# A change to a kernel

A Trainium2 kernel in raw Bass. Each change is traced through the code before it is run; then its result is given, and at the end why.

## The inputs

From the reference program:

~~~python
kernel_name = 'mk_decoder_postln_d4_seqx_r4_2c54ce'
~~~

The reference program's inputs, by name, type and shape:

~~~text
x: float32 [8, 256, 256]
ctx_1024: float32 [8, 120, 256]
fside_SxS2_0: float32 [256, 120]
mask_BxSxS2_ik1: int32 [8, 256, 120]
mask_BxS2_if0: int32 [8, 120]
L0_attn_Wq: float32 [256, 256]
L0_attn_bq: float32 [256]
L0_attn_Wk: float32 [256, 256]
L0_attn_bk: float32 [256]
L0_attn_Wv: float32 [256, 256]
L0_attn_bv: float32 [256]
L0_attn_Wo: float32 [256, 256]
L0_attn_bo: float32 [256]
L0_xattn_Wq: float32 [256, 256]
L0_xattn_bq: float32 [256]
L0_xattn_Wk: float32 [256, 256]
L0_xattn_bk: float32 [256]
L0_xattn_Wv: float32 [256, 256]
L0_xattn_bv: float32 [256]
L0_ffn_Wg: float32 [256, 8]
L0_ffn_W_in: float32 [8, 256, 1024]
L0_ffn_W_out: float32 [8, 512, 256]
L1_attn_w_lqkv: float32 [128, 384]
L1_attn_b_lqkv: float32 [384]
L1_attn_w_gqkv: float32 [128, 384]
L1_attn_b_gqkv: float32 [384]
L1_attn_w_comp: float32 [1024, 256]
L1_attn_b_comp: float32 [256]
L1_attn_w_lproj: float32 [128, 128]
L1_attn_b_lproj: float32 [128]
L1_attn_w_gproj: float32 [128, 128]
L1_attn_b_gproj: float32 [128]
L1_attn_w_gate: float32 [256, 2]
L1_attn_b_gate: float32 [2]
L1_xattn_WQ: float32 [16, 256, 16]
L1_xattn_WK: float32 [16, 256, 16]
L1_xattn_WV: float32 [16, 256, 16]
L1_xattn_WO: float32 [256, 256]
L1_ffn_weight: float32 [256, 256]
L1_ffn_bias: float32 [256]
L2_attn_proj_w: float32 [256, 768]
L2_attn_proj_b: float32 [768]
L2_attn_filter_time: float32 [2, 1, 512, 256]
L2_xattn_Wq: float32 [256, 256]
L2_xattn_bq: float32 [256]
L2_xattn_Wk: float32 [256, 256]
L2_xattn_bk: float32 [256]
L2_xattn_Wv: float32 [256, 256]
L2_xattn_bv: float32 [256]
L2_xattn_random_weights: float32 [256, 256]
L2_xattn_random_bias: float32 [256]
L2_ffn_router_W: float32 [256, 15]
L2_ffn_router_b: float32 [15]
L2_ffn_sW1: float32 [256, 256]
L2_ffn_sb1: float32 [256]
L2_ffn_sW2: float32 [256, 256]
L2_ffn_sb2: float32 [256]
L2_ffn_eW1: float32 [15, 256, 256]
L2_ffn_eb1: float32 [15, 256]
L2_ffn_eW2: float32 [15, 256, 256]
L2_ffn_eb2: float32 [15, 256]
L3_attn_Wq: float32 [256, 256]
L3_attn_bq: float32 [256]
L3_attn_Wk: float32 [256, 256]
L3_attn_bk: float32 [256]
L3_attn_Wv: float32 [256, 2048]
L3_attn_bv: float32 [2048]
L3_attn_gamma: float32 [256]
L3_attn_beta: float32 [256]
L3_xattn_Wq: float32 [256, 256]
L3_xattn_Wk: float32 [256, 256]
L3_xattn_Wv: float32 [256, 256]
L3_xattn_gq: float32 [16]
L3_xattn_bq: float32 [16]
L3_xattn_gk: float32 [16]
L3_xattn_bk: float32 [16]
L3_xattn_Wp: float32 [256, 256]
L3_xattn_bp: float32 [256]
L3_ffn_wqkv: float32 [2, 256, 1536]
L3_ffn_q_scale: float32 [2, 64]
L3_ffn_k_scale: float32 [2, 64]
L3_ffn_wo: float32 [2, 512, 256]
L3_ffn_ln_g: float32 [2, 256]
L3_ffn_ln_b: float32 [2, 256]
L3_ffn_w1: float32 [2, 256, 1364]
L3_ffn_b1: float32 [2, 1364]
L3_ffn_w2: float32 [2, 682, 256]
L3_ffn_b2: float32 [2, 256]
~~~

## The kernel

This version passes the check below. Parts that the changes do not touch are left out, as marked.

~~~python
from contextlib import ExitStack, contextmanager
import numpy as np
import concourse.bass as bass
from concourse import mybir
F32 = mybir.dt.float32
BF16 = mybir.dt.bfloat16
I32 = mybir.dt.int32
U32 = mybir.dt.uint32
ALU = mybir.AluOpType
ACT = mybir.ActivationFunctionType
AX = mybir.AxisListType
P = 128
B, L, D = 8, 256, 256
LC = 120
T = B * L
TILES = T // P
GROUP = 2 * L
GROUPS = T // GROUP
# ... lines 19 to 457 left out
def run_late(nc, K, t, body, bank, make_r=None, load=lambda sp, g: None):
# ... lines 459 to 461 left out
    with nc.Fori(0, GROUPS - 1) as g:
        body(g + 1, late_tail(nc, K, t, g, bank, make_r, load))
    last = late_tail(nc, K, t, GROUPS - 1, bank, make_r, load)
# ... lines 465 to 486 left out
def tail_tensor(nc, pe, K, t, before=0, bank=0):
# ... lines 488 to 499 left out
def tail_scalar(nc, a, K, t, g, before=0, round=0, bank=0):
# ... lines 501 to 673 left out
def at_step(t, every, count):
    return t // every if t >= 0 and t % every == 0 and t // every < count else None
# ... lines 676 to 760 left out
    STEPS = QUADS * (B - 1) + BACK + 8
# ... lines 762 to 1097 left out
    STEPS = B + 5
# ... lines 1099 to 1225 left out
def mixture_top2(nc, K):
# ... lines 1227 to 1259 left out
    STEPS = HT * (GROUPED + 2)
# ... lines 1261 to 1263 left out
    with turn(nc, K) as block:
# ... lines 1265 to 1317 left out
        def _(pe):
# ... lines 1319 to 1356 left out
            for g in range(GROUPS):
# ... lines 1358 to 1423 left out
        def _(v):
# ... lines 1425 to 1431 left out
            logits = K.bank[1][:, :].rearrange("p (j g e) -> p g j e", j=GT, g=GROUPS)[:, :, :, 0:E]
            by_group = lambda x: x.rearrange("p (g j) e -> p g j e", g=GROUPS)
            then(nc.vector.tensor_reduce(top.rearrange("p (g j) -> p g j", g=GROUPS), logits, AX.X, ALU.max))
            nc.vector.tensor_tensor(by_group(prob), logits,
                                    top.rearrange("p (g j) -> p g j", g=GROUPS).unsqueeze(3).broadcast_to(
                                        [P, GROUPS, GT, E]), ALU.subtract).then_inc(S.max_done, 1)
# ... lines 1438 to 1473 left out
            far = float(2 * E * CAPACITY)
            then(nc.vector.tensor_scalar(none, none, -far, far, ALU.mult, ALU.add))
            then(nc.vector.tensor_tensor(place, place, none, ALU.add))
            then(nc.vector.scalar_tensor_tensor(out=place, in0=by_rank(wheref), scalar=float(CAPACITY), in1=place,
                                                op0=ALU.mult, op1=ALU.add))
            then(nc.vector.tensor_scalar(high, place, 1.0 / P, 0.5 / P - 0.5, ALU.mult, ALU.add))
            then(nc.vector.tensor_scalar(high, high, ROUND, None, ALU.add))
            then(nc.vector.tensor_scalar(high, high, ROUND, None, ALU.subtract))
            then(nc.vector.scalar_tensor_tensor(out=low, in0=high, scalar=-float(P), in1=place, op0=ALU.mult, op1=ALU.add))
            wide = [P, TOP * TILES, SLOTS]
            of = lambda x: x.rearrange("p c i -> p (c i)").unsqueeze(2)
            each = entries.rearrange("p c i n s -> p (c i) n s")
            then(nc.vector.tensor_tensor(in_high.rearrange("p c i s -> p (c i) s"), numbers.unsqueeze(1).broadcast_to(wide),
                                         of(high).broadcast_to(wide), ALU.is_equal))
            for n, value in enumerate((serial, share)):
                ins = nc.vector.tensor_tensor(each[:, :, n, :], in_high.rearrange("p c i s -> p (c i) s"),
                                              of(value).broadcast_to(wide), ALU.mult)
            ins.then_inc(entries_done, 1)
            for c in range(TOP):
                for i in range(0, TILES, 4):
                    nc.vector.tensor_tensor(in_low[:, c, i:i + 4, :], lanes.unsqueeze(1).broadcast_to([P, 4, P]),
                                            low[:, c, i:i + 4].unsqueeze(2).broadcast_to([P, 4, P]), ALU.is_equal
                                            ).then_inc(low_done, 1)
            v.wait_ge(S.aux_done, 4)
            then(nc.vector.tensor_copy(listed.rearrange("p n s -> p (n s)"), K.bank[5][:, 0:2 * SLOTS]))
            entry, number = listed[:, 0, :], gates
            then(nc.vector.tensor_scalar(number, entry, 0.5, -0.75, ALU.mult, ALU.add))
            then(nc.vector.tensor_scalar(number, number, ROUND, None, ALU.add))
            then(nc.vector.tensor_scalar(number, number, ROUND, 0.0, ALU.subtract, ALU.max))
            nc.vector.tensor_copy(token, number).then_inc(tokens_listed, 1)
            v.wait_ge(tokens_listed, 1)
            then(nc.vector.tensor_scalar(number, entry, 0.5, FAR, ALU.is_lt, ALU.mult))
            then(nc.vector.scalar_tensor_tensor(out=number, in0=entry, scalar=-1.0, in1=number, op0=ALU.add, op1=ALU.add))
            nc.vector.tensor_copy(back, number).then_inc(backs_listed, 1)
            def store_inner(q, m):
                n, at = PARTS[q][2] * P, HT * q + m
                v.wait_ge(S.gelu_done, at + 1)
                if m == 0 and q >= 2:
                    v.wait_ge(S.out_done, tiles_before[q - 1])
                nc.vector.tensor_tensor(hT[:, q % 2, m, 0:n], K.bank[2 * (at % 2) + 1][:, 0:n], gelu[:, at % 2, 0:n],
                                        ALU.mult).then_inc(S.inner_stored, 1)
            def store_out(j):
                v.wait_ge(S.out_done, j + 1)
                if j >= RING:
                    v.wait_ge(K.sent_top2[j % RING], 16 * (j // RING))
                nc.vector.tensor_scalar(y[:, j % RING, :], K.bank[4 + j % 2][:, 0:D], listed[:, 1, j:j + 1], None,
                                        ALU.mult).then_inc(S.out_stored, 1)
            def add_back(b):
                x2 = K.x_tok[:, 2 * b:2 * b + 2, :]
                v.wait_ge(S.back_summed, b + 1)
                nc.vector.tensor_tensor(x2, x2, K.bank[b % 4][:, :].rearrange("p (i d) -> p i d", i=2), ALU.add
                                        ).then_inc(S.residual_done, 1)
            for t in range(STEPS):
                q, m = divmod(t, HT)
                if q < GROUPED:
                    store_inner(q, m)
                if 1 <= q <= GROUPED and m < PARTS[q - 1][2]:
                    store_out(tiles_before[q - 1] + m)
            for b in range(B + 1):
                if b < B:
                    add_back(b)
                    batch_statistics(nc, v, K, tail, b)
                if b:
                    batch_normalise(nc, v, K, tail, b - 1)
def causal_masks(nc, p, K, masks):
    for m, _ in masks:
        nc.gpsimd.memset(m, 0.0).then_inc(K.S.pool_step, 1)
    p.wait_ge(K.S.pool_step, len(masks))
    for m, kind in masks:
        sign = -1 if kind == "recent" else 1
        ins = nc.gpsimd.affine_select(out=m, in_=m, compare_op=ALU.is_ge, fill=MASKED, base=0,
                                      pattern=[[-sign, P]], channel_multiplier=sign)
        ins.then_inc(K.S.pool_step, 1)
    p.wait_ge(K.S.pool_step, 2 * len(masks))
    for m, kind in masks:
        if kind == "paired":
            nc.gpsimd.affine_select(out=m[:, 0:P // 2], in_=m[:, 0:P // 2], compare_op=ALU.is_gt, fill=MASKED,
                                    base=P // 2, pattern=[[0, P // 2]], channel_multiplier=-1)
def local_global_attention(nc, K):
    W, S, A = weights_of(K, 3), K.S, Arena(K)
# ... lines 1554 to 1560 stand in the diff
    vh, gvh = A(2, 2, H, 32), A(H, 32)
    probs, probsT = A(3, 2, 3 * P), A(2, 2, 3 * P)
    low, outT, o, den = A(2, 2, 2), A(2, L), A(2, 2, P), A(2, 2, 4)
    oT, ogT = A(2, L), A(P, 4)
    both, junk = A(2, 2, D), A(D)
    logit, top, gate, total = A(GT, 2), A(GT), A(GT, 2), A(GT)
    hide, parity, qk_bias = A(4 * P), A(2), A(6)
    tail = tail_buffers2(A)
    def batch_of_unit(u):
        g, r = divmod(u, SPAN)
        return 2 * g + r // 4 if r < 8 else None
    def blocks(u):
        if batch_of_unit(u) is None:
            return ((0, 0, P, 3 * P),)
        return ((0, 0, P, 0), (1, P, 2 * P, P))
    def heads(u):
        m = u % 4
        return [4 * (m // 2) + m % 2 + 2 * s for s in range(2)]
    def units_through(b):
        return SPAN * (b // 2) + 4 * (b % 2) + 4
    def locals_in(e):
        return e - e // 3
    with turn(nc, K) as block:
        @block.sync
        def _(sp):
            follow_weights(sp, K, 3)
            fill = K.rows_in.rearrange("(n p) c -> p n c", p=P)
            for k in range(KT):
                sp.dma_start(fill[:, :, k * P:(k + 1) * P], K.ident[:].unsqueeze(1).broadcast_to([P, 62, P])
                             ).then_inc(K.rows_cleared, 16)
            sp.dma_start(fill[:, :, D:D + 2], K.blank[:].unsqueeze(1).broadcast_to([P, 62, 2])
                         ).then_inc(K.rows_cleared, 16)
        @block.gpsimd
        def _(p):
            nc.gpsimd.memset(vh, 0.0).then_inc(S.masks_done, 1)
            nc.gpsimd.memset(hide, 0.0).then_inc(S.masks_done, 1)
            nc.gpsimd.memset(gvh, 0.0).then_inc(S.masks_done, 1)
            p.wait_ge(S.masks_done, 3)
            nc.gpsimd.memset(vh[:, :, :, :, HD:HD + 1], 1.0)
            nc.gpsimd.memset(gvh[:, :, HD:HD + 1], 1.0)
            for at in (0, 2 * P, 3 * P):
                ins = nc.gpsimd.affine_select(out=hide[:, at:at + P], in_=hide[:, at:at + P], compare_op=ALU.is_ge,
                                              fill=-MASKED, base=0, pattern=[[-1, P]], channel_multiplier=1)
            ins.then_inc(S.masks_done, 1)
            p.wait_ge(S.masks_done, 4)
            paired = hide[:, 3 * P:3 * P + P // 2]
            nc.gpsimd.affine_select(out=paired, in_=paired, compare_op=ALU.is_gt, fill=-MASKED, base=P // 2,
                                    pattern=[[0, P // 2]], channel_multiplier=-1).then_inc(S.masks_done, 1)
            for b in range(B):
                batch_power(nc, p, K, tail, b)
        @block.tensor
        def _(pe):
            def project_qk(b):
                if b == 0:
                    weights_are_in(pe, K, 3)
                x = K.x_feat[:, 0, b * L:(b + 1) * L]
                if b % 2 == 0 and b:
                    pe.wait_ge(S.gk_stored, b // 2)
                if b % 2:
                    pe.wait_ge(S.k_stored, b)
                mm(nc, K.bank[YA][:, 0:L], [(W["lq"][:, 0, :], x)])
                mm(nc, K.bank[YA][:, L:2 * L], [(W["lk"][:, 0, :], x)]).then_inc(S.qk_done, 1)
            def project_v(b):
                if b % 2:
                    pe.wait_ge(S.v_stored, b)
                elif b == 2:
                    pe.wait_ge(S.gv_stored, 1)
                elif b:
                    pe.wait_ge(S.y_added, b - 2)
                for i in range(2):
                    ins = mm(nc, K.bank[YV][:, i * P:(i + 1) * P],
                             [(K.x_feat[:, 0, (2 * b + i) * P:(2 * b + i + 1) * P], W["lv"][:, 0, :])])
                ins.then_inc(S.v_done, 1)
            def compress(g):
                if g:
                    pe.wait_ge(S.cg_stored, g)
                if g >= 2:
                    pe.wait_ge(S.xT_stored, 2 * (g - 1))
                mm(nc, K.bank[YX][:, 0:P],
                   [(W["comp"][:, 2 * r + k, :], K.x_feat[:, k, g * GROUP:(g + 1) * GROUP].rearrange(
# ... lines 1641 to 1649 left out
            def scores(u):
                b = batch_of_unit(u)
                if b is None:
                    pe.wait_ge(S.gk_stored, u // SPAN + 1)
# ... lines 1654 to 1674 left out
                        e = (u - 4) // 4
                        pe.wait_ge((S.back0_stored, S.back1_stored)[s], locals_in(e) if s else e)
                    for c in range(1 if batch_of_unit(u) is None else 3):
                        ins = nc.tensor.transpose(K.bank[TB[s]][:, c * P:(c + 1) * P],
                                                  probs[:, u % 3, s, c * P:(c + 1) * P], K.ident[:])
                    ins.then_inc(S.probsT_done, 1)
            def products(u):
                b = batch_of_unit(u)
                pe.wait_ge(S.pair0_stored, u + 1)
                pe.wait_ge(S.pair1_stored, u + 1)
                if b is None:
                    pe.wait_ge(S.gv_stored, u // SPAN + 1)
                elif u % 4 == 0:
                    pe.wait_ge(S.v_stored, b + 1)
                if u >= 2 and u % 2 == 0:
                    pe.wait_ge(S.outT_stored, u // 2)
                for i in range(1 if b is None else 2):
                    for s, h in enumerate(heads(u)):
                        rows = slice(32 * (h % 4), 32 * (h % 4) + 32)
                        if b is None:
                            ins = nc.tensor.matmul(K.bank[X][rows, 0:P], gvh[:, h, :], probsT[:, u % 2, s, 0:P],
                                                   start=True, stop=True)
                        else:
                            ins = nc.tensor.matmul(K.bank[X][rows, i * P:L], vh[:, b % 2, i, h, :],
                                                   probsT[:, u % 2, s, 2 * i * P:(2 + i) * P],
                                                   start=i == 0, stop=i == 1)
                ins.then_inc(S.out_done, 1)
            def turn_out(n):
                pe.wait_ge(S.outT_stored, n + 1)
                pe.wait_ge(S.side_added, min(2 * n + 5, UNITS))
                if n:
                    pe.wait_ge(S.out_stored, n)
                for i in range(1 if batch_of_unit(2 * n) is None else 2):
                    ins = nc.tensor.transpose(K.bank[SM[i]][:, 3 * P:4 * P], outT[:, n % 2, i * P:(i + 1) * P],
                                              K.ident[:])
                ins.then_inc(S.out_turned, 1)
            def turn_back(e):
                pe.wait_ge(S.out_stored, 2 * e + 2)
                pe.wait_ge(S.pair0_stored, min(4 * e + 7, UNITS))
                pe.wait_ge(S.pair1_stored, min(4 * e + 7, UNITS))
                if e:
                    pe.wait_ge(S.back0_stored, e)
                    pe.wait_ge(S.back1_stored, locals_in(e))
                for i in range(1 if e % 3 == 2 else 2):
                    ins = nc.tensor.transpose(K.bank[TB[i]][:, 3 * P:4 * P], o[:, e % 2, i, :], K.ident[:])
                ins.then_inc(S.oT_done, 1)
            def output(b):
                g = b // 2
                pe.wait_ge(S.back0_stored, 3 * g + 3)
                pe.wait_ge(S.back1_stored, 2 * g + 2)
                if b % 2:
                    pe.wait_ge(S.y_added, b)
                elif g < GROUPS - 1:
                    pe.wait_ge(S.gv_stored, g + 2)
                else:
                    pe.wait_ge(S.y_added, b)
                repeated = ogT.rearrange("p c r -> p (c r)")
                for i in range(2):
                    mm(nc, K.bank[YV][:, i * D:i * D + P], [(oT[:, b % 2, i * P:(i + 1) * P], W["lproj"][:, 0, :])])
                    at = (2 * (b % 2) + i) * P
                    ins = mm(nc, K.bank[YV][:, i * D + P:(i + 1) * D], [(repeated[:, at:at + P], W["gproj"][:, 0, :])])
                ins.then_inc(S.y_done, 1)
            def turn_x(b):
                pe.wait_ge(S.cg_stored, min(b // 2 + 2, GROUPS))
                if b:
                    pe.wait_ge(S.xT_stored, b)
                batch_turn(nc, pe, K, b, YX)
            for t in range(STEPS):
                keep_busy(nc, K, K.bank[X], {0: 4, 4: 5}.get(t, 0))
                if (n := at_step(t - LEAD - 5, 2, QUADS)) is not None:
                    turn_out(n)
                for i in range(2):
                    if (g := at_step(t - 4 * i, SPAN, GROUPS)) is not None:
                        project_qk(2 * g + i)
                if (u := at_step(t - LEAD, 1, UNITS)) is not None:
                    scores(u)
                if (e := at_step(t - LEAD - 8, 4, EVENTS)) is not None:
                    turn_back(e)
                if (g := at_step(t - 8, SPAN, GROUPS)) is not None:
                    project_global(g)
# ... lines 1755 to 1761 stand in the diff
                        project_v(2 * g + i)
                for i in range(2):
                    if (g := at_step(t - 22 - i, SPAN, GROUPS)) is not None:
                        output(2 * g + i)
                if (u := at_step(t - LEAD - 2, 1, UNITS)) is not None:
                    products(u)
                if (u := at_step(t - LEAD - 1, 1, UNITS)) is not None:
                    turn_probs(u)
        @block.scalar
        def _(a):
            def store_qk(b):
                if b == 0:
                    weights_are_in(a, K, 3)
                    a.wait_ge(S.tables_done, 2)
                a.wait_ge(S.qk_done, b + 1)
                if b >= 2:
                    a.wait_ge(S.scores_done, units_through(b - 2))
                nc.scalar.activation(qT[:, b % 2, :], K.bank[YA][:, 0:L], ACT.Identity, bias=qk_bias[:, 0:1],
                                     scale=-HD ** -0.5)
                for s in range(2):
                    ins = nc.scalar.activation(kz[:, b % 2, s, :], K.bank[YA][:, L:2 * L], ACT.Identity,
                                               bias=qk_bias[:, 1 + s:2 + s], scale=parity[:, s:s + 1])
                ins.then_inc(S.k_stored, 1)
            def store_compressed(g):
                a.wait_ge(S.cg_done, g + 1)
                if g:
                    a.wait_ge(S.gv_done, g)
                nc.scalar.activation(cg, K.bank[YX][:, 0:P], ACT.Identity, bias=W["bcomp"][:, 0, :]
                                     ).then_inc(S.cg_stored, 1)
            def store_global(g):
                a.wait_ge(S.gk_done, g + 1)
                if g:
                    a.wait_ge(S.scores_done, SPAN * g)
                nc.scalar.activation(gq, K.bank[YA][:, 0:P], ACT.Identity, bias=qk_bias[:, 3:4], scale=-HD ** -0.5)
                for s in range(2):
                    ins = nc.scalar.activation(gkz[:, s, :], K.bank[YA][:, P:2 * P], ACT.Identity,
                                               bias=qk_bias[:, 4 + s:5 + s], scale=parity[:, s:s + 1])
                ins.then_inc(S.gk_stored, 1)
            def exps(u):
                a.wait_ge(S.side_added, u + 1)
                for s in range(2):
                    for i, at, width, _ in blocks(u):
                        p = probs[:, u % 3, s, at:at + width]
                        ins = nc.scalar.activation(p, p, ACT.Exp, bias=low[:, u % 2, i, s:s + 1], scale=-1.0)
                ins.then_inc(S.probs_done, 1)
            def store_probs(u):
                w = P if batch_of_unit(u) is None else 3 * P
                a.wait_ge(S.probsT_done, 2 * u + 1)
                if u >= 2:
                    a.wait_ge(S.out_done, u - 1)
                nc.scalar.copy(probsT[:, u % 2, 0, 0:w], K.bank[TB[0]][:, 0:w]).then_inc(S.pair0_stored, 1)
            def store_out(n):
                w = P if batch_of_unit(2 * n) is None else L
                a.wait_ge(S.out_done, 2 * n + 2)
                if n >= 2:
                    a.wait_ge(S.out_turned, n - 1)
                nc.scalar.copy(outT[:, n % 2, 0:w], K.bank[X][:, 0:w]).then_inc(S.outT_stored, 1)
            def store_back(e):
                g, r = divmod(e, 3)
                a.wait_ge(S.oT_done, e + 1)
                turned = K.bank[TB[0]][:, 3 * P:4 * P]
                if g:
                    a.wait_ge(S.y_done, 2 * g if r == 2 else 2 * g - 1 + r)
                if r == 2:
                    nc.scalar.copy(ogT, spread(turned, 4)).then_inc(S.back0_stored, 1)
                else:
                    nc.scalar.copy(oT[:, r, 0:P], turned).then_inc(S.back0_stored, 1)
            def gates(g):
                a.wait_ge(S.gate_done, g + 1)
                if g:
                    a.wait_ge(S.residual_done, 2 * g)
# ... lines 1833 to 1839 stand in the diff
                for i in range(2):
                    if (g := at_step(t - 4 * i, SPAN, GROUPS)) is not None:
                        store_qk(2 * g + i)
                if (n := at_step(t - LEAD - 3, 2, QUADS)) is not None:
                    store_out(n)
                if (u := at_step(t - LEAD - 1, 1, UNITS)) is not None:
                    store_probs(u)
                if (g := at_step(t - 24, SPAN, GROUPS)) is not None:
                    gates(g)
                if (e := at_step(t - LEAD - 8, 4, EVENTS)) is not None:
                    store_back(e)
                if (u := at_step(t - LEAD, 1, UNITS)) is not None:
                    exps(u)
                if (g := at_step(t - 6, SPAN, GROUPS)) is not None:
                    store_compressed(g)
        @block.vector
        def _(v):
            then = Chain(v, S.vector_step)
            weights_are_in(v, K, 3)
            nc.vector.tensor_reduce(parity, K.head_mask[:].rearrange("p (h s) -> p s h", s=2), AX.X, ALU.add
                                    ).then_inc(S.tables_done, 1)
            for n, name in ((0, "blq"), (3, "bgq")):
                nc.vector.tensor_scalar(qk_bias[:, n:n + 1], W[name][:, 0, :], -HD ** -0.5, None, ALU.mult)
            v.wait_ge(S.tables_done, 1)
            for n, name in ((1, "blk"), (4, "bgk")):
                ins = nc.vector.tensor_scalar(qk_bias[:, n:n + 2], parity, W[name][:, 0, 0:1], None, ALU.mult)
            ins.then_inc(S.tables_done, 1)
            def store_v(b):
                v.wait_ge(S.v_done, b + 1)
                if b == 0:
                    v.wait_ge(S.masks_done, 5)
                if b >= 2:
                    v.wait_ge(S.out_done, units_through(b - 2))
                nc.vector.tensor_tensor(vh[:, b % 2, :, :, 0:HD],
                                        K.bank[YV][:, 0:L].rearrange("p (i h d) -> p i h d", i=2, h=H),
                                        W["blv"].rearrange("p i (h d) -> p i h d", h=H).broadcast_to([P, 2, H, HD]),
                                        ALU.add).then_inc(S.v_stored, 1)
            def store_gv(g):
                v.wait_ge(S.gv_done, g + 1)
                if g:
                    v.wait_ge(S.out_done, SPAN * g)
                nc.vector.tensor_tensor(gvh[:, :, 0:HD], K.bank[YV][:, 0:P].rearrange("p (h d) -> p h d", h=H),
                                        W["bgv"][:, 0, :].rearrange("p (h d) -> p h d", h=H), ALU.add
                                        ).then_inc(S.gv_stored, 1)
            def lows(u):
                v.wait_ge(S.scores_done, u + 1)
                if u >= 3:
                    v.wait_ge(S.probsT_done, 2 * (u - 2))
                if u >= 2:
                    v.wait_ge(S.probs_done, u - 1)
                for s in range(2):
                    for i, at, width, mask in blocks(u):
                        ins = nc.vector.tensor_tensor_reduce(probs[:, u % 3, s, at:at + width],
                                                             K.bank[SM[s]][:, at:at + width], hide[:, mask:mask + width],
                                                             1.0, 3e38, ALU.add, ALU.min, low[:, u % 2, i, s:s + 1])
                ins.then_inc(S.side_added, 1)
            def store_probs(u):
                w = P if batch_of_unit(u) is None else 3 * P
                v.wait_ge(S.probsT_done, 2 * u + 2)
                if u >= 2:
                    v.wait_ge(S.out_done, u - 1)
                nc.vector.tensor_copy(probsT[:, u % 2, 1, 0:w], K.bank[TB[1]][:, 0:w]).then_inc(S.pair1_stored, 1)
            def normalise(n):
                tiles = 1 if batch_of_unit(2 * n) is None else 2
                e, half = divmod(n, 2)
                v.wait_ge(S.out_turned, n + 1)
                if n:
                    v.wait_ge(S.out_stored, n)
                if half == 0 and e >= 2:
                    v.wait_ge(S.oT_done, e - 1)
                turned = [K.bank[SM[i]][:, 3 * P:4 * P].rearrange("p (h d) -> p h d", h=4) for i in range(tiles)]
                for i in range(tiles):
                    ins = nc.vector.reciprocal(den[:, n % 2, i, :], turned[i][:, :, HD])
                ins.then_inc(S.sums_done, 1)
                v.wait_ge(S.sums_done, n + 1)
                for i in range(tiles):
                    ins = nc.vector.tensor_tensor(
                        o[:, e % 2, i, half * 64:half * 64 + 64].rearrange("p (h d) -> p h d", h=4),
                        turned[i][:, :, 0:HD], spread(den[:, n % 2, i, :], HD), ALU.mult)
                ins.then_inc(S.out_stored, 1)
            def store_back(e):
                v.wait_ge(S.oT_done, e + 1)
                g, r = divmod(e, 3)
                if g:
                    v.wait_ge(S.y_done, 2 * g - 1 + r)
                nc.vector.tensor_copy(oT[:, r, P:2 * P], K.bank[TB[1]][:, 3 * P:4 * P]).then_inc(S.back1_stored, 1)
            def gate_logits(b):
                g, i = divmod(b, 2)
                v.wait_ge(S.y_done, b + 1)
                if b >= 2:
                    v.wait_ge(S.residual_done, b - 1)
                nc.vector.tensor_tensor(both[:, i, :, :], K.bank[YV][:, :].rearrange("p (i d) -> p i d", i=2),
                                        W["bproj"].broadcast_to([P, 2, D]), ALU.add).then_inc(S.y_added, 1)
                v.wait_ge(S.y_added, b + 1)
                if g:
                    v.wait_ge(S.hid_done, g)
                for n in range(2):
                    for c in range(2):
                        then(nc.vector.tensor_tensor_reduce(junk, both[:, i, n, :], W["wgate"][:, 0, c * D:(c + 1) * D],
                                                            1.0, 0.0, ALU.mult, ALU.add, logit[:, 2 * i + n, c:c + 1]))
            def gate_tops(g):
                then(nc.vector.tensor_tensor(logit, logit, W["bgate"].broadcast_to([P, GT, 2]), ALU.add))
                then(nc.vector.tensor_reduce(top, logit, AX.X, ALU.max))
                nc.vector.tensor_tensor(logit, logit, spread(top, 2), ALU.subtract).then_inc(S.gate_done, 1)
            def gate_shares(g):
                v.wait_ge(S.hid_done, g + 1)
                then(nc.vector.tensor_reduce(total, gate, AX.X, ALU.add))
                then(nc.vector.reciprocal(total, total))
                then(nc.vector.tensor_tensor(gate, gate, spread(total, 2), ALU.mult))
            def residual(b):
                for n in range(2):
                    for c in range(2):
                        x = K.x_tok[:, 2 * b + n, c * P:(c + 1) * P]
                        i = 2 * (b % 2) + n
                        ins = nc.vector.scalar_tensor_tensor(out=x, in0=both[:, b % 2, n, c * P:(c + 1) * P],
                                                             scalar=gate[:, i, c:c + 1], in1=x, op0=ALU.mult, op1=ALU.add)
                ins.then_inc(S.residual_done, 1)
            for t in range(STEPS):
                if (u := at_step(t - LEAD, 1, UNITS)) is not None:
                    lows(u)
                for i in range(2):
                    if (g := at_step(t - 22 - i, SPAN, GROUPS)) is not None:
                        gate_logits(2 * g + i)
                if (n := at_step(t - LEAD - 5, 2, QUADS)) is not None:
                    normalise(n)
                if (g := at_step(t - 24, SPAN, GROUPS)) is not None:
                    gate_tops(g)
                for i in range(2):
                    if (g := at_step(t - 4 * i - 1, SPAN, GROUPS)) is not None:
                        store_v(2 * g + i)
                if (u := at_step(t - LEAD - 1, 1, UNITS)) is not None:
                    store_probs(u)
                if (e := at_step(t - LEAD - 8, 4, EVENTS)) is not None and e % 3 < 2:
                    store_back(e)
                if (g := at_step(t - 8, SPAN, GROUPS)) is not None:
                    store_gv(g)
                if (g := at_step(t - 25, SPAN, GROUPS)) is not None:
                    gate_shares(g)
# ... lines 1978 to 1986 stand in the diff
    q = Names()
    q.w16 = K.weights[:, at:at + KT * D // 2].bitcast(BF16).rearrange("p (k d) -> p k d", k=KT)
    small = K.weights[:, at + KT * D // 2:at + KT * D // 2 + 32]
    q.peak, q.peaks, q.most, q.scale, q.back = small[:, 0:B], small[:, 8:10], small[:, 10:11], small[:, 12:14], small[:, 14:16]
    q.out_scale = small[:, 16:17]
    q.w_peaks, q.w_scales = small[:, 18:20], small[:, 20:22]
    q.above = K.weights[:, PLACE[6] + words(6) + 7 * 1024:PLACE[6] + words(6) + 10 * 1024]
    assert PLACE[4] + words(4) <= PLACE[6] and PLACE[6] + words(6) + 10 * 1024 <= PLACE[7]
    return q
def side_attention(nc, K):
    W, S, A = weights_of(K, 4), K.S, Arena(K)
    H, HD = 16, 16
    QUADS, LEAD, RING = 4, 4, 4
    UNITS = B * QUADS
    BACK = LEAD + 5
    STEPS = QUADS * (B - 1) + BACK + 8
    SCORES, TURNED, X, Y, Z = (0, 1), (2, 3), (4, 5), 6, 7
    qT, kz, vh = A(2, KT, L), A(2, 2, KT, LC), A(3, H, 32)
    probs, probsT = A(RING, 2, 2, 2, LC), A(2, 2, 2 * L)
    neg_max, parity = A(RING, 8), A(2)
    c = heads_out(nc, K, A, W["wo"], X, Z)
    q, next_w = quant_buffers(K), weights_of(K, 5)["w"]
    w_scaled, w_power = q.above[:, 0:512], q.above[:, 512:1024]
    w_most, w_spread = q.above[:, 1024:1025], q.above[:, 1032:1032 + P]
    w_peak_found, w_peak_turned, w_peak_spread = S.bias_loaded_4, S.bias_loaded_5, S.row_loaded_6
    w_chained = S.row_loaded_7
    with turn(nc, K) as block:
        @block.sync
        def _(sp):
            follow_weights(sp, K, 4)
            follow_weights(sp, K, 5)
            follow_weights(sp, K, 6)
        @block.gpsimd
        def _(p):
            def subtract(u):
                p.wait_ge(S.max_done, u + 1)
                rows = probs[:, u % RING, :, :, :, :].rearrange("p r i s k -> p (r i s) k")
                nc.gpsimd.tensor_tensor(rows, rows, neg_max[:, u % RING, :].unsqueeze(2).broadcast_to([P, 8, LC]), ALU.add
                                        ).then_inc(S.hid_stored, 1)
            nc.gpsimd.memset(vh, 0.0).then_inc(S.pool_step, 1)
            p.wait_ge(S.pool_step, 1)
            nc.gpsimd.memset(vh[:, :, :, HD:HD + 1], 1.0).then_inc(S.pool_step, 1)
            for t in range(STEPS):
                if (b := at_step(t - BACK - 5, QUADS, B)) is not None:
                    c.power(p, b)
                if (u := at_step(t - LEAD, 1, UNITS)) is not None:
                    subtract(u)
        @block.tensor
        def _(pe):
            def project(b, keys):
                if keys:
                    pe.wait_ge(S.q_stored, b + 1)
                elif b:
                    pe.wait_ge(S.v_stored, b)
                x, width, w = ((K.ctx_feat[:, :, b * LC:(b + 1) * LC], LC, W["wk"]) if keys else
                               (K.x_feat[:, :, b * L:(b + 1) * L], L, W["wq"]))
                for m in range(KT):
                    ins = mm(nc, K.bank[Y][:, m * width:(m + 1) * width],
                             [(w[:, k, m * P:(m + 1) * P], x[:, k, :]) for k in range(KT)])
                ins.then_inc(S.k_done if keys else S.q_done, 1)
            def project_v(b):
                pe.wait_ge(S.k_stored, b + 1)
                mm(nc, K.bank[Y][0:LC, 0:D],
                   [(K.ctx_feat[:, k, b * LC:(b + 1) * LC], W["wv"][:, k, :]) for k in range(KT)]).then_inc(S.v_done, 1)
            def scores(u):
                b, n = divmod(u, QUADS)
                if n == 0:
                    pe.wait_ge(S.q_stored, b + 1)
                    pe.wait_ge(S.k_stored, b + 1)
                if u:
                    pe.wait_ge(S.side_added, u)
                for i in range(2):
                    for r in range(2):
                        rows = slice(32 * (2 * (n % 2) + r), 32 * (2 * (n % 2) + r) + 32)
                        ins = nc.tensor.matmul(
                            K.bank[SCORES[r]][:, 2 * i * LC:2 * (i + 1) * LC].rearrange("p (s k) -> p s k", s=2),
                            qT[rows, b % 2, n // 2, i * P:(i + 1) * P], kz[rows, b % 2, :, n // 2, :], start=True, stop=True)
                ins.then_inc(S.scores_done, 1)
            def turn_probs(u):
                pe.wait_ge(S.probs_done, u + 1)
# ... lines 2067 to 2236 left out
    STEPS = B + 3
# ... lines 2238 to 2360 left out
    ORDER, STEPS = 2, B + 4
# ... lines 2362 to 2620 left out
    STEPS = B + 5
# ... lines 2622 to 2784 left out
def mixture_top3(nc, K):
# ... lines 2786 to 2824 left out
    with turn(nc, K) as block:
# ... lines 2826 to 2908 left out
        def _(pe):
            weights_are_in(pe, K, 8)
            wr = K.weights[:, 64 * D + 32 + 2 * D:64 * D + 32 + 2 * D + 48]
            for g in range(GROUPS):
# ... lines 2913 to 2935 left out
            for n in range(GROUPS):
# ... lines 2937 to 2942 left out
            for g in range(GROUPS):
# ... lines 2944 to 2990 left out
            pe.wait_ge(S.shareT_stored, GROUPS)
# ... lines 2992 to 3028 left out
        def _(a):
# ... lines 3030 to 3035 left out
            for g in range(GROUPS):
# ... lines 3037 to 3064 left out
        def _(v):
# ... lines 3066 to 3069 left out
            logits = K.bank[1][:, :].rearrange("p (j g e) -> p g j e", j=GT, g=GROUPS)[:, :, :, 0:E]
            by_group = lambda x: x.rearrange("p (g j) e -> p g j e", g=GROUPS)
            then(nc.vector.tensor_tensor(by_group(prob), logits,
                                         W["br"][:, :, 0:E].unsqueeze(1).broadcast_to([P, GROUPS, GT, E]), ALU.add))
# ... lines 3074 to 3131 left out
            for n in range(GROUPS):
# ... lines 3133 to 3176 left out
    STEPS = PAIRS * (B - 1) + BACK + 3
# ... lines 3178 to 3489 left out
    STEPS = QUADS * (B - 1) + BACK + 5
# ... lines 3491 to 3785 left out
    STEPS = UNITS + LEAD + 6
# ... lines 3787 to 4137 left out
    STEPS = HT * (B - 1) + OUT + 5
# ... lines 4139 to 4554 left out
~~~

## The check

Each version is built for the chip and then run in the instruction-level simulator with its race detector on. The run must end, and the outputs must be finite and agree with the reference within bounds. A version can fail by a data race, a semaphore race, a deadlock, NaN or inf, wrong values, a read of memory that it has not written, or a refusal by the build. The simulator fills memory that was never written with NaN and refuses most reads of bytes that still belong to an earlier tile.

## Change 1, to the kernel above

~~~diff
--- before.py
+++ after.py
@@ -1554,7 +1554,7 @@
     H, HD = 8, 16
     SPAN, LEAD = 12, 4
     UNITS, QUADS, EVENTS = GROUPS * SPAN, GROUPS * SPAN // 2, GROUPS * 3
-    STEPS = (GROUPS - 1) * SPAN + 29
+    STEPS = (GROUPS - 1) * SPAN + 30
     SM, TB, X, YA, YV, YX = (0, 1), (2, 3), 4, 5, 6, 7
     qT, kz = A(2, L), A(2, 2, L)
     gq, gkz, cg = A(P), A(2, P), A(P)
@@ -1755,7 +1755,7 @@
                 if (g := at_step(t - 6, SPAN, GROUPS)) is not None:
                     compress(g)
                 for i in range(2):
-                    if (g := at_step(t - 27 - i, SPAN, GROUPS)) is not None:
+                    if (g := at_step(t - 28 - i, SPAN, GROUPS)) is not None:
                         turn_x(2 * g + i)
                 for i in range(2):
                     if (g := at_step(t - 4 * i - 1, SPAN, GROUPS)) is not None:
@@ -1833,7 +1833,7 @@
                 nc.scalar.activation(gate, logit, ACT.Exp).then_inc(S.hid_done, 1)
             for t in range(STEPS):
                 for i in range(2):
-                    if (g := at_step(t - 27 - i, SPAN, GROUPS)) is not None:
+                    if (g := at_step(t - 28 - i, SPAN, GROUPS)) is not None:
                         batch_store(nc.scalar.copy, a, K, 2 * g + i, YX)
                 if (g := at_step(t - 8, SPAN, GROUPS)) is not None:
                     store_global(g)
@@ -1978,9 +1978,11 @@
                 for i in range(2):
                     if (g := at_step(t - 25 - i, SPAN, GROUPS)) is not None:
                         residual(2 * g + i)
+                for i in range(2):
+                    if (g := at_step(t - 26 - i, SPAN, GROUPS)) is not None:
                         batch_statistics(nc, v, K, tail, 2 * g + i)
                 for i in range(2):
-                    if (g := at_step(t - 26 - i, SPAN, GROUPS)) is not None:
+                    if (g := at_step(t - 27 - i, SPAN, GROUPS)) is not None:
                         batch_normalise(nc, v, K, tail, 2 * g + i)
 def quant_buffers(K):
     at = HIGH + words(5)
~~~

### Trace

1. Hunks in order.
 - `STEPS` grows from `(GROUPS - 1) * SPAN + 29` to `+ 30`. GROUPS is 2048/512 = 4, so 65 becomes 66.
 - PE: `turn_x(2 * g + i)` moves from offset 27+i to 28+i. It touches bank YX (7), `cg_stored` and `xT_stored`.
 - ScalarE: `batch_store(..., YX)` moves to 28+i. It reads YX, and `x_feat` is its apparent target.
 - VectorE: `residual` stays at 25+i, `batch_statistics` moves to its own loop at 26+i, and `batch_normalise` moves to 27+i. These touch `x_tok`, `tail` and `residual_done`. No tile, shape or operand is new.

2. Does every moved event still fit the loop? The last g is 3 and the last i is 1. `turn_x(7)` and `batch_store(7)` fall at t = 28+1+36 = 65, and `range(66)` reaches 65. `batch_normalise(7)` falls at 64, `batch_statistics(7)` at 63. The extra trip must not add other events: `at_step` requires `t // every < count`. `output` ends at 22+1+36 = 59, `scores` at 4+47 = 51 and `turn_back` at 12+44 = 56. All eight batches run once.

3. VectorE order. Before, t=25 held residual(0), stats(0), and t=26 held residual(1), stats(1), normalise(0). Now t=25 holds residual(0), t=26 holds residual(1), stats(0), t=27 holds stats(1), normalise(0), and t=28 holds normalise(1). Stats and normalise keep their mutual order 0, 1, N0, N1. The only swap is residual(1) ahead of stats(0). Residual(1) writes `x_tok` tiles 2 and 3, while batch 0 owns tiles 0 and 1, so the bytes are disjoint.

4. Does stats(0) still see residual(0) landed? The Trainium skill says back-to-back VectorE instructions do not make a read after write safe, so a wait is needed. The body of `batch_statistics` is left out, so its wait cannot be read. Any threshold on `residual_done` is still met in batch order, because `ins.then_inc(S.residual_done, 1)` is raised only by this queue, once per batch. The change adds instructions between the write and the read and removes no wait.

5. Can `both` or `gate` be overwritten before residual reads them? Residual has not moved. `gate_logits(2)` at t=34 waits `residual_done` ≥ 1, and `gates(1)` waits `residual_done` ≥ 2. Both close on those lines.

6. Bank YX. PE writes it in `compress(g)` at 6, 18, 30, 42 and in `turn_x` at 28, 29, 40, 41, 52, 53, 64, 65. The delay leaves `turn_x(1)` at 29, one step before `compress(2)` at 30. `pe.wait_ge(S.xT_stored, 2 * (g - 1))` asks for 2, given by ScalarE's stores at 28 and 29. `compress(3)` at 42 asks for 4, stored at 40 and 41. In the other direction, `turn_x(0)` waits `cg_stored` ≥ 2 (compress at 18), `turn_x(2)` at 40 waits 3 (compress at 30), and `turn_x(4)` at 52 waits 4 (compress at 42). Successive turns wait `xT_stored` ≥ b. The bank has an ordered owner throughout.

7. Is there a cycle at t=28? PE blocks in `turn_x(0)` until VectorE's normalise(0), late in its step 27. VectorE's step 27 needs `lows(23)`, whose scores PE issued at 27; `normalise(9)`, turned at PE step 27; and `store_probs(22)`, turned at the end of PE step 27. None needs PE step 28. PE in step 28 before `turn_x`: `project_qk(5)` waits `k_stored` ≥ 5 (ScalarE step 24), and `turn_back(4)` waits `out_stored` ≥ 10 (VectorE step 27), `pair0_stored` ≥ 23 (ScalarE step 27) and `pair1_stored` ≥ 23 (VectorE step 27).

8. ScalarE opens step 28 with `batch_store(0)`, waiting for that turn; everything PE needs up to there was issued by ScalarE at 27 or earlier. At t=29, `turn_x(1)` needs VectorE step 28: `lows(24)` wants scores from PE step 28 and `probs_done` ≥ 23, which `exps(22)` gave at ScalarE step 26. `project_v(5)` follows `turn_x(1)` in PE step 29, and `store_v(5)` is at VectorE step 29, after normalise(1). No cycle. Later groups repeat with the 12-step period.

9. `x_feat` overwrite. `batch_store(0)` replaces batch 0's columns, whose readers (`project_qk`, `project_v`, `compress(0)`) are PE steps 0 to 6. Delay only widens that distance. Pool's `batch_power` takes batches in order and is unmoved; the stats it follows keep their order.

10. Weighing. This is a uniform one-step delay of stats, normalise, turn and store, with STEPS raised to match. The riskiest place is YX at t=29/30, closed by `pe.wait_ge(S.xT_stored, 2 * (g - 1))`. What remains open is the unseen tail helpers, whose relative order is kept. The forecast is a pass.

Verdict before the run: it passes the check (chance of passing: 92 in 100).

### Result

The version passed the check. It also gave the right result on a Trainium2 chip.

## Why change 1 passed

A near version deadlocked:

~~~text
DeadlockException: Deadlock detected!
simulate(): machine quiescent with 44 timeline(s) still parked — deadlock:
  core 0 I-4994: parked on SemWait { wait: SyncWait { sync_type: semaphore, id: 165, ant_name: Some("odd_var_done_or_k_normed"), wait_mode: sem_ge_imm, wait_value: Some(3), wait_reg: None }, receive_overhead_ns: 35 }
  core 0 I-5707: parked on SemWait { wait: SyncWait { sync_type: semaphore, id: 176, ant_name: Some("odd_xT_stored"), wait_mode: sem_ge_imm, wait_value: Some(2), wait_reg: None }, receive_overhead_ns: 29 }
[cut]
~~~

From that version to this one:

~~~diff
--- before.py
+++ after.py
@@ -1555,5 +1555,5 @@
     SPAN, LEAD = 12, 4
     UNITS, QUADS, EVENTS = GROUPS * SPAN, GROUPS * SPAN // 2, GROUPS * 3
-    STEPS = (GROUPS - 1) * SPAN + 32
+    STEPS = (GROUPS - 1) * SPAN + 30
     SM, TB, X, YA, YV, YX = (0, 1), (2, 3), 4, 5, 6, 7
     qT, kz = A(2, L), A(2, 2, L)
@@ -1756,5 +1756,5 @@
                     compress(g)
                 for i in range(2):
-                    if (g := at_step(t - 30 - i, SPAN, GROUPS)) is not None:
+                    if (g := at_step(t - 28 - i, SPAN, GROUPS)) is not None:
                         turn_x(2 * g + i)
                 for i in range(2):
@@ -1834,5 +1834,5 @@
             for t in range(STEPS):
                 for i in range(2):
-                    if (g := at_step(t - 30 - i, SPAN, GROUPS)) is not None:
+                    if (g := at_step(t - 28 - i, SPAN, GROUPS)) is not None:
                         batch_store(nc.scalar.copy, a, K, 2 * g + i, YX)
                 if (g := at_step(t - 8, SPAN, GROUPS)) is not None:
@@ -1977,11 +1977,11 @@
                     gate_shares(g)
                 for i in range(2):
-                    if (g := at_step(t - 27 - i, SPAN, GROUPS)) is not None:
+                    if (g := at_step(t - 25 - i, SPAN, GROUPS)) is not None:
                         residual(2 * g + i)
                 for i in range(2):
-                    if (g := at_step(t - 28 - i, SPAN, GROUPS)) is not None:
+                    if (g := at_step(t - 26 - i, SPAN, GROUPS)) is not None:
                         batch_statistics(nc, v, K, tail, 2 * g + i)
                 for i in range(2):
-                    if (g := at_step(t - 29 - i, SPAN, GROUPS)) is not None:
+                    if (g := at_step(t - 27 - i, SPAN, GROUPS)) is not None:
                         batch_normalise(nc, v, K, tail, 2 * g + i)
 def quant_buffers(K):
~~~

The tight place is bank YX, which `compress` and `turn_x` share on the PE queue. `compress(2)` falls at t = 30 and waits `pe.wait_ge(S.xT_stored, 2 * (g - 1))`, that is 2. Only the stores of batches 0 and 1, after `turn_x(0)` and `turn_x(1)`, can supply that count. The passing line `at_step(t - 28 - i, SPAN, GROUPS)` puts those turns at t = 28 and 29, before that wait in PE program order; a further delay of one step would put `turn_x(1)` at 30, below `compress(2)`. `compress(3)` at 42 needs 4, and its turns run at 40 and 41.

The near version used `t - 30 - i`. In its step 30, `compress(2)` is written above `turn_x(0)`, and `turn_x(1)` comes only at 31. The PE waits for a count that needs turns queued behind the wait. The message shows a wait on `odd_xT_stored` for 2 (I-5707), which matches; it does not name the instruction, so the pairing is likely. The wait for 3 on `odd_var_done_or_k_normed` (I-4994) is likely a consequence; the printed lines do not show that wait.

The rule comes from the code: an increment that a queue waits for must not depend on work placed later on that same queue.

The trace in hindsight. The forecast was right. Step 6 decided it: it names `compress(2)` at 30, its threshold of 2, and stores at 28 and 29. Recounting gives the same numbers there and for the waits listed in steps 5, 7 and 8.

Step 3 says "The only swap is residual(1) ahead of stats(0)". That holds among the moved helpers, but not on the whole queue: `lows(22)`, at t = 26, now also precedes stats(0).

Step 7's list of PE waits in step 28 leaves out `scores(24)`, part of whose body is not printed, and the `back0_stored` and `back1_stored` waits of `turn_back(4)`. Steps 4, 6, 7, 8, 9 and 10 rest on left-out bodies: `batch_statistics`, `batch_normalise`, `batch_store`, `batch_turn` and `batch_power`. The run settles that their waits hold in the simulator here, and the chip gave the right result.

To carry over. When a stage of a software-pipelined loop is delayed, compare its new step, and its place inside that step, with every wait on the same queue that needs its result. Here `turn_x` had to stay before `compress(2)` at t = 30.
